# A change to a kernel

A Trainium2 kernel in Tile. Each change is traced through the code before it is run; then its result is given, and at the end why.

## The inputs

From the reference program:

~~~python
kernel_name = 'mk_flamingo_gated_d2_seqx_r4_b9f3e1'
~~~

The reference program's inputs, by name, type and shape:

~~~text
x: float32 [32, 112, 256]
ctx_512: float32 [32, 375, 128]
g_xattn: float32 [2]
g_ffn: float32 [2]
L0_xattn_Wq: float32 [256, 256]
L0_xattn_bq: float32 [256]
L0_xattn_Wk: float32 [128, 256]
L0_xattn_bk: float32 [256]
L0_xattn_Wv: float32 [128, 256]
L0_xattn_bv: float32 [256]
L0_xattn_Wo: float32 [256, 256]
L0_xattn_bo: float32 [256]
L0_ffn_wf: float32 [256, 256]
L0_ffn_uf: float32 [256, 256]
L0_ffn_bf: float32 [256]
L0_ffn_wi: float32 [256, 256]
L0_ffn_ui: float32 [256, 256]
L0_ffn_bi: float32 [256]
L0_ffn_wc: float32 [256, 256]
L0_ffn_uc: float32 [256, 256]
L0_ffn_bc: float32 [256]
L0_ffn_wo: float32 [256, 256]
L0_ffn_uo: float32 [256, 256]
L0_ffn_bo: float32 [256]
L0_ffn_in_c: float32 [256]
L1_xattn_Wq: float32 [256, 1024]
L1_xattn_Wk: float32 [128, 1024]
L1_xattn_Wv: float32 [128, 1024]
L1_xattn_Wo: float32 [1024, 256]
L1_xattn_bo: float32 [256]
L1_ffn_centroids: float32 [64, 256]
L1_ffn_expert_biases: float32 [64]
L1_ffn_Ws_up: float32 [256, 128]
L1_ffn_Ws_down: float32 [128, 256]
L1_ffn_W_up: float32 [64, 256, 128]
L1_ffn_W_down: float32 [64, 128, 256]
~~~

## The kernel

This version passes the check below. Parts that the changes do not touch are left out, as marked.

~~~python
from contextlib import ExitStack
import concourse.bass as bass
import concourse.tile as tile
from concourse import mybir
from concourse._compat import with_exitstack
from concourse.masks import make_identity
F32 = mybir.dt.float32
BF16 = mybir.dt.bfloat16
I32 = mybir.dt.int32
AF = mybir.ActivationFunctionType
ALU = mybir.AluOpType
AX = mybir.AxisListType
PSUM = bass.MemoryType.PSUM
DRAM = bass.MemoryType.DRAM
B, S, D = 32, 112, 256
LKV, DC = 375, 128
NH = 16
KC, NKC = 125, 3
G = 4
NG = B // G
GT = G * S
# ... lines 22 to 29 stand in the diff
EPS = 1e-5
REPLACED = -3.0e38
C_BQ, C_BK, C_BV, C_INC, C_BG = 0, 2, 4, 6, 8
R_BO0, R_BOF, R_BO1, R_EB, R_G = 0, 256, 512, 768, 832
NROW = 836
@with_exitstack
def flamingo_kernel(ctx: ExitStack, tc: tile.TileContext, a: dict, out: bass.AP):
    nc = tc.nc
    const = ctx.enter_context(tc.tile_pool(name="const", bufs=1))
    ident = const.tile([128, 128], F32, tag="ident", name="ident")
    make_identity(nc, ident)
    eps = const.tile([S, 1], F32, tag="eps", name="eps")
    nc.gpsimd.memset(eps, EPS)
    cols = const.tile([128, 14], F32, tag="cols", name="cols")
    nc.sync.dma_start(cols, a["cols"])
    rows = const.tile([S, NROW], F32, tag="rows", name="rows")
    nc.sync.dma_start(rows, a["rows"].partition_broadcast(S))
    tg = const.tile([S, 4], F32, tag="tg", name="tg")
    nc.scalar.activation(tg, rows[:, R_G : R_G + 4], AF.Tanh)
# ... lines 49 to 55 stand in the diff
        earlier, ones[:S, :S], [[1, S]], ALU.is_gt, 0.0, base=0, channel_multiplier=-1
# ... lines 57 to 66 stand in the diff
    nc.vector.tensor_copy(e_col, e_col32)
    place32 = const.tile([S, G, TOPK], I32, tag="place32", name="place32")
    nc.gpsimd.iota(place32, [[S * TOPK, G], [1, TOPK]], base=0, channel_multiplier=TOPK)
# ... lines 70 to 76 stand in the diff
    nc.sync.dma_start(cent, a["centT"].rearrange("(c p) e -> p c e", p=128))
    dram = ctx.enter_context(tc.tile_pool(name="dram", bufs=1, space=DRAM))
    xrows = dram.tile([E * NT, PW], F32, tag="xrows", name="xrows")
    yrows = dram.tile([NT * TOPK, D], F32, tag="yrows", name="yrows")
    def disjoint(group, ins):
        tc.declare_no_dep(ins.ins, group=group, reason="other rows")
# ... lines 83 to 88 stand in the diff
        st = small.tile([S, 6], F32, tag="bn", name=f"bn_{b}")
        nc.vector.bn_stats(st, xs[b // G][:, b % G, :])
        nc.vector.bn_aggr(stats[:, b, :], st)
    def inverse_std(tag):
        sd = small.tile([S, B], F32, tag="sd", name=f"sd_{tag}", bufs=1)
        nc.scalar.activation(sd, stats[:, :, 1], AF.Sqrt, bias=eps)
        rstd = small.tile([S, B], F32, tag="rstd", name=f"rstd_{tag}", bufs=2)
        nc.vector.reciprocal(rstd, sd)
        return rstd
    def normed_T(g, rstd, dst, psum, tag, pool=None, ptag="mm"):
        xn = (pool or work).tile([S, G, D], F32, tag="xn", name=f"xn_{tag}_{g}")
        for j in range(G):
            b = g * G + j
            nc.vector.tensor_scalar(
                xn[:, j, :], xs[g][:, j, :], stats[:, b, 0:1], rstd[:, b : b + 1],
                ALU.subtract, ALU.mult,
            )
        for c in range(2):
            pt = psum.tile([128, GT], F32, tag=ptag, name=f"ptx_{tag}_{g}_{c}")
            for j in range(G):
                nc.tensor.transpose(
                    pt[:, j * S : (j + 1) * S], xn[:, j, c * 128 : (c + 1) * 128], ident[:S, :S]
                )
            nc.vector.tensor_copy(dst[:, c, :], pt)
    def add_gated(b, branch, gate):
        xb = xs[b // G][:, b % G, :]
        nc.vector.scalar_tensor_tensor(xb, branch, tg[:, gate : gate + 1], xb, ALU.mult, ALU.add)
        row_stats(b)
    def output_rows(pools, tag, b, oT, w, nchunk, bias, gate):
        po = pools["ps_m"].tile([S, D], F32, tag="mm", name=f"po_{tag}_{b}")
        for c in range(nchunk):
            nc.tensor.matmul(
                po, oT[:, c, :], w[:, c, :], start=(c == 0), stop=(c == nchunk - 1)
            )
# ... lines 123 to 202 stand in the diff
            )
            nc.vector.tensor_tensor(
                pick, pick, w[:, j, :].unsqueeze(1).to_broadcast([S, TOPK, E]), ALU.mult
            )
            nc.vector.tensor_reduce(row[:, j, P_W : P_W + 8], pick, AX.X, ALU.add)
            nc.vector.tensor_scalar(
                row[:, j, P_SLOT : P_SLOT + 8], slots[:, j, :], -1.0, None, ALU.add
            )
            nc.vector.tensor_scalar(at[:, j, :], slots[:, j, :], -1.0, None, ALU.add)
            for k in range(TOPK):
                disjoint("xrows", nc.gpsimd.indirect_dma_start(
                    out=xrows[:, :],
                    out_offset=bass.IndirectOffsetOnAxis(ap=at[:, j, k : k + 1], axis=0),
                    in_=row[:, j, :], in_offset=None,
                    bounds_check=E * NT - 1, oob_is_err=False,
                ))
            yield
    with ExitStack() as att:
        cpool = att.enter_context(tc.tile_pool(name="ctxT", bufs=1))
        cts = [cpool.tile([DC, G, LKV], F32, tag=f"c{g}", name=f"c{g}") for g in range(NG)]
        with ExitStack() as ph:
            wp = ph.enter_context(tc.tile_pool(name="w0", bufs=1))
            wq = wp.tile([128, 2, NH, 32], F32, tag="wq", name="wq0")
            wk = wp.tile([DC, NH, 32], F32, tag="wk", name="wk0")
            wv = wp.tile([DC, 2 * D], F32, tag="wv", name="wv0")
            wo = wp.tile([128, 2, D], F32, tag="wo", name="wo0")
            with tc.tile_pool(name="w0in", bufs=1) as wi:
                wq_in = wi.tile([128, 2, D], F32, tag="wq", name="wq0_in")
                wk_in = wi.tile([DC, D], F32, tag="wk", name="wk0_in")
                nc.sync.dma_start(
                    xs[0], a["x"][0:G].rearrange("b s d -> s b d")
# ... lines 234 to 237 left out
                bq = wp.tile([128, 2, 2], F32, tag="bq", name="bq0")
                bk = wp.tile([128, 2, 2], F32, tag="bk", name="bk0")
                nc.vector.memset(bq, 0.0)
                nc.vector.memset(bk, 0.0)
                for dst, col in ((bk, C_BK), (bq, C_BQ)):
                    for i in range(4):
                        for r in range(2):
                            lo = 64 * r + 16 * i
                            nc.scalar.dma_start(
                                dst[32 * i : 32 * i + 16, :, r],
# ... lines 248 to 259 left out
            for g in range(1, NG):
                nc.sync.dma_start(
                    xs[g], a["x"][g * G : (g + 1) * G].rearrange("b s d -> s b d")
                )
                nc.sync.dma_start(cts[g], a["ctxT"][:, g * G : (g + 1) * G, :])
            one = wp.tile([128, 1], F32, tag="one", name="one0")
            nc.vector.tensor_reduce(
                one, ident.rearrange("p (a j) -> p j a", j=32)[:, 16, :], AX.X, ALU.add
# ... lines 268 to 270 left out
            nc.vector.tensor_tensor(bk4, bk4, one.to_broadcast([128, 4]), ALU.add)
            vs = []
            for i in range(2):
                v = wp.tile([KC, NKC, NH, 32], F32, tag=f"v{i}", name=f"v0_{i}")
# ... lines 275 to 283 left out
            kvp = ph.enter_context(tc.tile_pool(name="kv0", bufs=2))
            ps_s = ph.enter_context(tc.tile_pool(name="ps_s0", bufs=5, space=PSUM))
            ps_m = ph.enter_context(tc.tile_pool(name="ps_m0", bufs=3, space=PSUM))
            xTs, qps, kTs, qas, pTs, outs = {}, {}, {}, {}, {}, {}
            def rstd0(g):
                t0 = g * G
                for b in range(t0, t0 + G):
                    row_stats(b)
                rs = small.tile([S, G], F32, tag="rs", name=f"rs0_{g}")
# ... lines 293 to 295 left out
            def turned0(g, rs):
                xT = xTs[g] = kvp.tile([128, 2, GT], F32, tag="xT", name=f"xTa_{g}", bufs=1)
# ... lines 298 to 303 left out
                for c in range(2):
                    pt = ps_m.tile([128, GT], F32, tag="mm", name=f"ptx_a0_{g}_{c}")
# ... lines 306 to 314 left out
                pq = ps_m.tile([128, GT], F32, tag="mm", name=f"pq0_{g}_{i}")
# ... lines 316 to 326 left out
                pk = ps_m.tile([128, LKV], F32, tag="mm", name=f"pk0_{n}")
# ... lines 328 to 334 left out
                pv = ps_m.tile([KC, 2, NH // 2, 16], F32, tag="mm", name=f"pv0_{b}_{kc}")
# ... lines 336 to 343 left out
            def quad(n, js, m, ks):
                if 0 <= n < 4 * B:
                    b, g, j0 = n // 4, n % 4, n // 4 % G * S
# ... lines 347 to 370 left out
            def with_max(n):
                b, g, j0 = n // 4, n % 4, n // 4 % G * S
                pm = ps_m.tile([128, S], F32, tag="mm", name=f"pm0_{n}")
# ... lines 374 to 380 left out
            def values_of(n):
# ... lines 382 to 386 left out
                po = ps_m.tile([128, S], F32, tag="mm", name=f"pav0_{n}")
# ... lines 388 to 394 left out
            def divided(b):
                oU = outs[b]
                pn = ps_m.tile([S, NH, 32], F32, tag="mm", name=f"pn_{b}")
# ... lines 398 to 401 left out
                on = outs[b] = kvp.tile([S, NH, 16], F32, tag="on", name=f"on_{b}")
# ... lines 403 to 405 left out
            def turned_back(b):
                on = outs[b].rearrange("p h j -> p (h j)")
                pb = ps_m.tile([128, 2, S], F32, tag="mm", name=f"pb0_{b}")
# ... lines 409 to 423 left out
            rs = None
            for n in range(4 * B + 6):
# ... lines 426 to 436 left out
                if b // G + 1 < NG and b % G == 1 and g == 3:
                    rs = rstd0(b // G + 1)
# ... lines 439 to 448 left out
        with ExitStack() as ph:
            wp = ph.enter_context(tc.tile_pool(name="wr", bufs=1))
# ... lines 451 to 463 left out
            ps_g = ph.enter_context(tc.tile_pool(name="ps_g", bufs=2, space=PSUM))
            ps_m = ph.enter_context(tc.tile_pool(name="ps_mr", bufs=2, space=PSUM))
            rstd = inverse_std("r")
            xTs = []
            def norm_r(g):
                xT = wp.tile([128, 2, GT], F32, tag=f"xT{g}", name=f"xTr_{g}")
                normed_T(g, rstd, xT, ps_m, "r")
                xTs.append(xT)
            def from_x(t):
                ps = []
                for q in range(3):
                    pg = ps_g.tile([128, 2, S], F32, tag=f"g{q}", name=f"pg{q}_{t}")
                    for m in range(2):
                        for k in range(2):
                            nc.tensor.matmul(
                                pg[:, m, :], wg[:, k, q * D + m * 128 : q * D + m * 128 + 128],
# ... lines 480 to 482 left out
                    ps.append(pg)
                return ps
            cT = rp.tile([128, 2, S], F32, tag="c", name="c_init")
            nc.vector.tensor_copy(
                cT, cols[:, C_INC : C_INC + 2].unsqueeze(2).to_broadcast([128, 2, S])
# ... lines 488 to 490 left out
            for t in range(B):
                if t % G == 0 and t // G + 1 < NG:
                    norm_r(t // G + 1)
                gates = []
                for q in range(3):
                    for m in range(2):
                        for k in range(2):
                            nc.tensor.matmul(
                                ps[q][:, m, :],
                                ug[:, k, q * D + m * 128 : q * D + m * 128 + 128], cT[:, k, :],
                                start=False, stop=(m == 1 and k == 1), skip_group_check=True,
                            )
                    gt = rp.tile([128, 2, S], F32, tag=f"gate{q}", name=f"gate{q}_{t}")
                    for m in range(2):
                        nc.scalar.activation(
                            gt[:, m, :], ps[q][:, m, :], AF.Tanh if q == 0 else AF.Sigmoid,
                            bias=cols[:, C_BG + 2 * q + m : C_BG + 2 * q + m + 1],
                        )
                    gates.append(gt)
                if t + 1 < B:
                    ps = from_x(t + 1)
                tanh_g, sig_i, sig_f = gates
                nc.vector.tensor_tensor(tanh_g, tanh_g, sig_i, ALU.mult)
                nc.vector.tensor_tensor(sig_f, sig_f, cT, ALU.mult)
                cT = rp.tile([128, 2, S], F32, tag="c", name=f"c_{t}")
                nc.vector.tensor_tensor(cT, tanh_g, sig_f, ALU.add)
            pc = ps_m.tile([S, D], F32, tag="mm", name="pc")
            for k in range(2):
                nc.tensor.matmul(pc, cT[:, k, :], uot[:, k, :], start=(k == 0), stop=(k == 1))
            cterm = rp.tile([S, D], F32, tag="cterm", name="cterm", bufs=1)
            nc.vector.tensor_tensor(cterm, pc, rows[:, R_BOF : R_BOF + D], ALU.add)
            for t in range(B):
                po = ps_m.tile([S, D], F32, tag="mm", name=f"ph_{t}")
                for k in range(2):
                    nc.tensor.matmul(
                        po, xTs[t // G][:, k, (t % G) * S : (t % G + 1) * S], wot[:, k, :],
                        start=(k == 0), stop=(k == 1),
                    )
                h = work.tile([S, D], F32, tag="t", name=f"h_{t}")
                nc.vector.tensor_tensor(h, po, cterm, ALU.add)
                nc.scalar.activation(h, h, AF.Tanh)
                add_gated(t, h, 2)
        with ExitStack() as ph:
            wp = ph.enter_context(tc.tile_pool(name="w1", bufs=1))
            wq = wp.tile([128, 2, INNER], F32, tag="wq", name="wq1")
            wk = wp.tile([DC, INNER], F32, tag="wk", name="wk1")
            wv = wp.tile([DC, INNER], F32, tag="wv", name="wv1")
            wo = wp.tile([128, 8, D], F32, tag="wo", name="wo1")
            nc.sync.dma_start(wq, a["wq1"].rearrange("(c p) m -> p c m", p=128))
            nc.sync.dma_start(wk, a["wk1"])
            nc.sync.dma_start(wv, a["wv1"])
            nc.sync.dma_start(wo, a["wo1"].rearrange("(c p) m -> p c m", p=128))
            pp = ph.enter_context(tc.tile_pool(name="p1", bufs=2))
            kvp = ph.enter_context(tc.tile_pool(name="kv1", bufs=2))
# ... lines 545 to 554 stand in the diff
                normed_T(g, rstd, xTs[g], ps_m, "a1")
            def queries1(h, c):
                if c == 0:
                    qTs[h] = kvp.tile([128, 8, 2 * S], F32, tag="qT", name=f"qT1_{h}")
                xT, t0 = xTs[h // 2], h % 2 * 2 * S
                pq = ps_m.tile([128, 2 * S], F32, tag="mm", name=f"pq1_{h}_{c}")
                for k in range(2):
                    nc.tensor.matmul(
                        pq, wq[:, k, c * 128 : (c + 1) * 128], xT[:, k, t0 : t0 + 2 * S],
                        start=(k == 0), stop=(k == 1),
                    )
                nc.vector.tensor_scalar(qTs[h][:, c, :], pq, 0.125, None, ALU.mult)
            def keys1(n, i):
                if n >= N:
                    return
# ... lines 570 to 572 left out
                pk = ps_m.tile([128, LKV], F32, tag="mm", name=f"pk1_{n}_{i}")
# ... lines 574 to 577 left out
                nc.scalar.copy(kTs[n][:, i, :], pk)
            def values1(n, lo, m):
                if n >= N:
# ... lines 581 to 585 left out
                pv = ps_m.tile([KC, m, 256], F32, tag="mm", name=f"pv1_{n}_{lo}")
# ... lines 587 to 593 left out
                else:
                    nc.scalar.copy(vs[n][:, lo : lo + m, :], pv)
            def scores1(n):
                if n >= N:
                    return
                b, g = n // 4, n % 4
                kT, qT, j0 = kTs[n], qTs[b // 2], b % 2 * S
                p = pp.tile([S, G, LKV], F32, tag="p", name=f"p_a1_{n}")
                nmax = small.tile([S, 4], F32, tag="nmax", name=f"nmax_a1_{n}")
                tot = small.tile([S, 4], F32, tag="tot", name=f"tot_a1_{n}")
                ps[n] = p, tot
                for j in range(4):
                    i, r0 = j // 2, 64 * (j % 2)
                    sc = ps_s.tile([S, LKV], F32, tag="s", name=f"ps_a1_{n}_{j}")
                    nc.tensor.matmul(
                        sc, qT[r0 : r0 + 64, 2 * g + i, j0 : j0 + S], kT[r0 : r0 + 64, i, :],
                        start=True, stop=True,
                    )
                    nc.vector.tensor_reduce(nmax[:, j : j + 1], sc, AX.X, ALU.max, negate=True)
                    nc.scalar.activation(
                        p[:, j, :], sc, AF.Exp,
                        bias=nmax[:, j : j + 1], accum_out=tot[:, j : j + 1],
                    )
            def normal1(n):
                if n >= N:
                    return
                p, tot = ps[n]
                inv = small.tile([S, 4], F32, tag="inv", name=f"inv_a1_{n}")
                nc.vector.reciprocal(inv, tot)
                for j in range(4):
                    nc.vector.tensor_scalar(
                        p[:, j, :], p[:, j, :], inv[:, j : j + 1], None, ALU.mult
                    )
            def turn1(n, kc):
                if not 0 <= n < N:
# ... lines 629 to 632 left out
                pt = ps_m.tile([KC, 4 * S], F32, tag="mm", name=f"pt_a1_{n}_{kc}")
                for j in range(4):
                    nc.tensor.transpose(
                        pt[:, j * S : (j + 1) * S], p[:, j, kc * KC : (kc + 1) * KC],
                        ident[:S, :S],
                    )
                if kc:
                    nc.scalar.copy(pTs[n][:, kc, :], pt)
                else:
                    nc.vector.tensor_copy(pTs[n][:, kc, :], pt)
            def values_of(n):
                if not 0 <= n < N:
                    return
                b, g = n // 4, n % 4
                pT, v = pTs.pop(n), vs.pop(n)
                if g == 0:
                    outs[b] = kvp.tile([128, 8, S], F32, tag="oT", name=f"oT1_{b}")
                po = ps_m.tile([128, 2, S], F32, tag="mm", name=f"pav1_{n}")
                for i in range(2):
                    for kc in range(NKC):
                        for r in range(2):
                            j = 2 * i + r
                            nc.tensor.matmul(
                                po[64 * r : 64 * r + 64, i, :], v[:, kc, 64 * j : 64 * j + 64],
                                pT[:, kc, j * S : (j + 1) * S],
                                start=(kc == 0), stop=(kc == NKC - 1),
                            )
                nc.vector.tensor_copy(outs[b][:, 2 * g : 2 * g + 2, :], po)
            def output1(n):
                if not 0 <= n < N:
                    return
                b, g = n // 4, n % 4
                if g == 0:
                    pos[b] = ps_o.tile([S, D], F32, tag="o", name=f"po_a1_{b}")
                for c in (2 * g, 2 * g + 1):
                    nc.tensor.matmul(
                        pos[b], outs[b][:, c, :], wo[:, c, :], start=(c == 0), stop=(c == 7)
                    )
                if g == 3:
                    t = work.tile([S, D], F32, tag="t", name=f"to_a1_{b}")
# ... lines 673 to 680 stand in the diff
            turned1(0)
            for c in range(8):
                queries1(0, c)
            for i in range(2):
                keys1(0, i)
            values1(0, 0, 2)
            values1(0, 2, 1)
            for n in range(N + 3):
                scores1(n)
                values_of(n - 2)
                output1(n - 3)
                keys1(n + 1, 0)
                turn1(n - 1, 0)
                values1(n + 1, 0, 2)
                turn1(n - 1, 1)
                normal1(n)
                keys1(n + 1, 1)
                turn1(n - 1, 2)
                values1(n + 1, 2, 1)
                h, c = n // 8 + 1, n % 8
                if h < B // 2:
                    if c == 0 and h % 2 == 0:
                        turned1(h // 2)
# ... lines 704 to 722 stand in the diff
    ps_x = moe.enter_context(tc.tile_pool(name="ps_x", bufs=2, space=PSUM))
# ... lines 724 to 820 stand in the diff
            first[:, 2 * n : 2 * n + 2].unsqueeze(2).to_broadcast([128, 2, 8]), ALU.is_equal,
        )
        both = small.tile([128, 2, 2, 8], F32, tag="both", name=f"both_{n}")
        nc.vector.tensor_tensor(
# ... lines 825 to 837 stand in the diff
        for i in range(2):
            for k in range(2):
# ... lines 840 to 897 stand in the diff
        if n == 0:
            rows_in(0)
            rows_in(1)
        if n + 2 < N:
            rows_in(n + 2)
        if n < N:
            turned(n)
        if 0 <= n - 1 < N:
            up(n - 1)
        if 0 <= n - 2 < N:
            hidden_turned(n - 2)
        if 0 <= n - 3 < N:
            down(n - 3)
    order.close()
    moe.close()
    ep = ctx.enter_context(tc.tile_pool(name="sum", bufs=3))
    for b in range(B):
        y = ep.tile([S, TOPK, D], F32, tag="y8", name=f"y8_{b}")
        nc.sync.dma_start(
            y, yrows[b * S * TOPK : (b + 1) * S * TOPK, :].rearrange("(p k) d -> p k d", k=TOPK)
        )
        nc.vector.tensor_tensor(y[:, 0:4], y[:, 0:4], y[:, 4:8], ALU.add)
        nc.vector.tensor_tensor(y[:, 0:2], y[:, 0:2], y[:, 2:4], ALU.add)
        nc.vector.tensor_tensor(y[:, 0], y[:, 0], y[:, 1], ALU.add)
        xb = xs[b // G][:, b % G, :]
        nc.vector.scalar_tensor_tensor(xb, y[:, 0], tg[:, 3:4], xb, ALU.mult, ALU.add)
        if b % G == G - 1:
            g = b // G
            nc.scalar.dma_start(out[g * G : (g + 1) * G].rearrange("b s d -> s b d"), xs[g])
def kernel(**inputs):
# ... lines 928 to 937 left out
    arrays = {
# ... lines 939 to 943 left out
        "rows": np.concatenate(
# ... lines 945 to 948 left out
        "wv0": wv0.reshape(DC, 2 * D),
# ... lines 950 to 959 left out
        "ws_up": i["L1_ffn_Ws_up"],
        "ws_down": i["L1_ffn_Ws_down"],
        "w_up": i["L1_ffn_W_up"].reshape(E, 2, 128, F).transpose(2, 0, 1, 3),
# ... lines 963 to 966 left out
    aps = {
        k[3:]: nc.dram_tensor(k, v.shape, mybir.dt.from_np(v.dtype), kind="ExternalInput").ap()
        for k, v in arrays.items()
    }
    out = nc.dram_tensor("out", (B, S, D), F32, kind="ExternalOutput").ap()
# ... lines 972 to 974 left out
~~~

## The check

Each version is built for the chip and then run in the instruction-level simulator with its race detector on. The run must end, and the outputs must be finite and agree with the reference within bounds. A version can fail by a data race, a semaphore race, a deadlock, NaN or inf, wrong values, a read of memory that it has not written, or a refusal by the build. The simulator fills memory that was never written with NaN and refuses most reads of bytes that still belong to an earlier tile. Tile gives a tile its slot at its first write; tiles of one tag take their slots in the order in which the code first writes them, while other ready work may be reordered; a deadlock over slots is found when the kernel is built.

## Change 1, to the kernel above

~~~diff
--- before.py
+++ after.py
@@ -22,8 +22,7 @@
 INNER = 1024
 E, F, TOPK = 64, 128, 8
 NT = B * S
-NBLK = (NT * TOPK + 127 * E) // 128
-NBLK += NBLK % 2
+NBLK = NT * TOPK // 128
 EW = 2 * F + D
 P_SLOT, P_W, P_DST, PW = D, D + 8, D + 16, D + 24
 NOWHERE = 1.0e6
@@ -49,7 +48,7 @@
     stats = const.tile([S, B, 2], F32, tag="stats", name="stats")
     ones = const.tile([128, 128], F32, tag="ones", name="ones")
     nc.gpsimd.memset(ones, 1.0)
-    ones16 = const.tile([S, S], BF16, tag="ones16", name="ones16")
+    ones16 = const.tile([S, 128], BF16, tag="ones16", name="ones16")
     nc.gpsimd.memset(ones16, 1.0)
     earlier = const.tile([S, S], F32, tag="earlier", name="earlier")
     nc.gpsimd.affine_select(
@@ -57,10 +56,16 @@
     )
     earlier16 = const.tile([S, S], BF16, tag="earlier16", name="earlier16")
     nc.vector.tensor_copy(earlier16, earlier)
-    e_row32 = const.tile([S, E], I32, tag="e_row32", name="e_row32")
-    nc.gpsimd.iota(e_row32, [[NT, E]], base=1, channel_multiplier=0)
+    count = const.tile([128, NBLK + 1], I32, tag="count", name="count")
+    nc.gpsimd.iota(count, [[128, NBLK + 1]], base=0, channel_multiplier=0)
+    steps = const.tile([128, NBLK + 1], F32, tag="steps", name="steps")
+    nc.vector.tensor_copy(steps, count)
+    e_row32 = const.tile([128, E], I32, tag="e_row32", name="e_row32")
+    nc.gpsimd.iota(e_row32, [[NT, E]], base=0, channel_multiplier=0)
+    e_row128 = const.tile([128, E], F32, tag="e_row128", name="e_row128")
     e_row = const.tile([S, E], F32, tag="e_row", name="e_row")
-    nc.vector.tensor_copy(e_row, e_row32)
+    nc.vector.tensor_copy(e_row128, e_row32)
+    nc.vector.tensor_scalar(e_row, e_row128[:S], 1.0, None, ALU.add)
     e_col32 = const.tile([128, 1], I32, tag="e_col32", name="e_col32")
     nc.gpsimd.iota(e_col32, [[0, 1]], base=0, channel_multiplier=1)
     e_col = const.tile([128, 1], F32, tag="e_col", name="e_col")
@@ -70,7 +75,7 @@
     place = const.tile([S, G, TOPK], F32, tag="place", name="place")
     nc.vector.tensor_copy(place, place32)
     seen = const.tile([S, G + 1, E], BF16, tag="seen", name="seen")
-    nc.vector.memset(seen[:, G, :], 0.0)
+    nc.vector.memset(seen[:, 0, :], 0.0)
     half = const.tile([S, G], F32, tag="half", name="half")
     nc.gpsimd.memset(half, -0.5)
     cent = const.tile([128, 2, E], F32, tag="cent", name="cent")
@@ -83,6 +88,12 @@
         tc.add_to_no_dep_group(group, ins.ins)
     xs = [const.tile([S, G, D], F32, tag=f"x{g}", name=f"x{g}") for g in range(NG)]
     small = ctx.enter_context(tc.tile_pool(name="small", bufs=4))
+    routes = ExitStack()
+    rtp = routes.enter_context(tc.tile_pool(name="route", bufs=1, side="right"))
+    su = rtp.tile([128, 2, F], F32, tag="su", name="su")
+    nc.gpsimd.dma_start(su, a["ws_up"].rearrange("(c p) f -> p c f", p=128))
+    sdn = rtp.tile([F, D], F32, tag="sdn", name="sdn")
+    nc.gpsimd.dma_start(sdn, a["ws_down"])
     attention = ExitStack()
     work = attention.enter_context(tc.tile_pool(name="work", bufs=2))
     def row_stats(b):
@@ -123,80 +134,97 @@
         t = work.tile([S, D], F32, tag="t", name=f"to_{tag}_{b}")
         nc.vector.tensor_tensor(t, po, rows[:, bias : bias + D], ALU.add)
         add_gated(b, t, gate)
-    def route(g, pool, psum):
-        t0 = g * G
-        rs = small.tile([S, G], F32, tag="rs", name=f"rs_{g}")
-        nc.gpsimd.tensor_scalar(rs, stats[:, t0 : t0 + G, 1], EPS, None, ALU.add)
-        nc.gpsimd.tensor_tensor(rs, rs, half, ALU.pow)
-        row = pool.tile([S, G, PW], F32, tag="row", name=f"row_{g}")
-        for j in range(G):
+    routed = [0]
+    def route(t0, n, pool, psum):
+        g, j0 = t0 // G, t0 % G
+        rs = small.tile([S, n], F32, tag="rs", name=f"rs_{t0}")
+        nc.gpsimd.tensor_scalar(rs, stats[:, t0 : t0 + n, 1], EPS, None, ALU.add)
+        nc.gpsimd.tensor_tensor(rs, rs, half[:, :n], ALU.pow)
+        row = pool.tile([S, n, PW], F32, tag="row", name=f"row_{t0}")
+        for j in range(n):
             nc.vector.tensor_scalar(
-                row[:, j, :D], xs[g][:, j, :], stats[:, t0 + j, 0:1], rs[:, j : j + 1],
+                row[:, j, :D], xs[g][:, j0 + j, :], stats[:, t0 + j, 0:1], rs[:, j : j + 1],
                 ALU.subtract, ALU.mult,
             )
         nc.gpsimd.tensor_scalar(
-            row[:, :, P_DST : P_DST + 8], place, float(g * GT * TOPK), None, ALU.add
+            row[:, :, P_DST : P_DST + 8], place[:, :n], float(t0 * S * TOPK), None, ALU.add
         )
         yield
-        xT = pool.tile([128, 2, GT], F32, tag="xTr", name=f"xTr_{g}", bufs=1)
+        xT = pool.tile([128, 2, n * S], F32, tag="xTr", name=f"xTr_{t0}")
         for c in range(2):
-            pt = psum.tile([128, GT], F32, tag="mm", name=f"ptr_{g}_{c}")
-            for j in range(G):
+            pt = psum.tile([128, n * S], F32, tag="mm", name=f"ptr_{t0}_{c}")
+            for j in range(n):
                 nc.tensor.transpose(
                     pt[:, j * S : (j + 1) * S], row[:, j, c * 128 : (c + 1) * 128], ident[:S, :S]
                 )
             nc.vector.tensor_copy(xT[:, c, :], pt)
         yield
-        pa = psum.tile([S, G, E], F32, tag="mm", name=f"pa_{g}")
-        for j in range(G):
+        pa = psum.tile([S, n, E], F32, tag="mm", name=f"pa_{t0}")
+        for j in range(n):
             for k in range(2):
                 nc.tensor.matmul(
                     pa[:, j, :], xT[:, k, j * S : (j + 1) * S], cent[:, k, :],
                     start=(k == 0), stop=(k == 1),
                 )
         def mat(name, dtype=F32):
-            return pool.tile([S, G, E], dtype, tag=name, name=f"{name}_{g}", bufs=1)
+            return pool.tile([S, n, E], dtype, tag=name, name=f"{name}_{t0}")
         w, biased, rest, chosen, slot = (
             mat("w"), mat("biased"), mat("rest"), mat("chosen", BF16), mat("slot")
         )
         nc.scalar.activation(w, pa, AF.Exp, scale=-1.0)
         nc.vector.tensor_tensor(
-            biased, pa, rows[:, R_EB : R_EB + E].unsqueeze(1).to_broadcast([S, G, E]), ALU.add
+            biased, pa, rows[:, R_EB : R_EB + E].unsqueeze(1).to_broadcast([S, n, E]), ALU.add
         )
         yield
+        pu = psum.tile([F, n * S], F32, tag="mm", name=f"pu_{t0}")
+        for k in range(2):
+            nc.tensor.matmul(pu, su[:, k, :], xT[:, k, :], start=(k == 0), stop=(k == 1))
+        hs = pool.tile([F, n * S], F32, tag="hs", name=f"hs_{t0}")
+        nc.scalar.activation(hs, pu, AF.Tanh, scale=0.5)
+        nc.vector.scalar_tensor_tensor(hs, hs, 1.0, pu, ALU.add, ALU.mult)
         nc.vector.tensor_scalar(w, w, 1.0, None, ALU.add)
         nc.vector.reciprocal(w, w)
-        top = small.tile([S, G, TOPK], F32, tag="top", name=f"top_{g}")
-        for j in range(G):
+        top = small.tile([S, n, TOPK], F32, tag="top", name=f"top_{t0}")
+        for j in range(n):
             nc.vector.max(top[:, j, :], biased[:, j, :])
             nc.vector.match_replace(rest[:, j, :], top[:, j, :], biased[:, j, :], REPLACED)
         nc.vector.tensor_tensor(chosen, rest, biased, ALU.not_equal)
         nc.vector.tensor_tensor(w, w, chosen, ALU.mult)
-        nc.gpsimd.tensor_copy(seen[:, 0, :], seen[:, G, :])
-        for j in range(G):
+        nc.gpsimd.tensor_copy(seen[:, 0, :], seen[:, routed[0], :])
+        for j in range(n):
             nc.gpsimd.tensor_tensor(
                 seen[:, j + 1, :], seen[:, j, :], chosen[:, j, :], ALU.add
             )
+        routed[0] = n
         yield
-        tot = small.tile([S, G], F32, tag="wtot", name=f"wtot_{g}")
+        for j in range(0, n, 2):
+            m = min(2, n - j)
+            po = psum.tile([S, m, D], F32, tag="mm", name=f"pos_{t0}_{j}")
+            for i in range(m):
+                nc.tensor.matmul(
+                    po[:, i, :], hs[:, (j + i) * S : (j + i + 1) * S], sdn, start=True, stop=True
+                )
+            xb = xs[g][:, j0 + j : j0 + j + m, :]
+            nc.vector.scalar_tensor_tensor(xb, po, tg[:, 3:4], xb, ALU.mult, ALU.add)
+        tot = small.tile([S, n], F32, tag="wtot", name=f"wtot_{t0}")
         nc.vector.tensor_reduce(tot, w, AX.X, ALU.add)
-        nc.vector.tensor_scalar(tot, tot, 1e-8, None, ALU.add)
+        nc.vector.tensor_scalar(tot, tot, 1e-8, 2.0, ALU.add, ALU.mult)
         nc.vector.reciprocal(tot, tot)
-        nc.vector.tensor_tensor(w, w, tot.unsqueeze(2).to_broadcast([S, G, E]), ALU.mult)
-        pr = psum.tile([S, G, E], F32, tag="mm", name=f"pr_{g}")
-        for j in range(G):
+        nc.vector.tensor_tensor(w, w, tot.unsqueeze(2).to_broadcast([S, n, E]), ALU.mult)
+        pr = psum.tile([S, n, E], F32, tag="mm", name=f"pr_{t0}")
+        for j in range(n):
             nc.tensor.matmul(pr[:, j, :], earlier16, chosen[:, j, :], start=True, stop=False)
-            nc.tensor.matmul(pr[:, j, :], ones16, seen[:, j, :], start=False, stop=True)
+            nc.tensor.matmul(pr[:, j, :], ones16[:, :S], seen[:, j, :], start=False, stop=True)
         nc.vector.tensor_tensor(
-            slot, pr, e_row.unsqueeze(1).to_broadcast([S, G, E]), ALU.add
+            slot, pr, e_row.unsqueeze(1).to_broadcast([S, n, E]), ALU.add
         )
         nc.vector.tensor_tensor(slot, slot, chosen, ALU.mult)
         yield
-        slots = small.tile([S, G, TOPK], F32, tag="slots", name=f"slots_{g}")
-        at = small.tile([S, G, TOPK], I32, tag="at", name=f"at_{g}")
-        for j in range(G):
+        slots = small.tile([S, n, TOPK], F32, tag="slots", name=f"slots_{t0}")
+        at = small.tile([S, n, TOPK], I32, tag="at", name=f"at_{t0}")
+        for j in range(n):
             nc.vector.max(slots[:, j, :], slot[:, j, :])
-            pick = pool.tile([S, TOPK, E], F32, tag="pick", name=f"pick_{g}_{j}")
+            pick = pool.tile([S, TOPK, E], F32, tag="pick", name=f"pick_{t0}_{j}")
             nc.vector.tensor_tensor(
                 pick, slot[:, j, :].unsqueeze(1).to_broadcast([S, TOPK, E]),
                 slots[:, j, :].unsqueeze(2).to_broadcast([S, TOPK, E]), ALU.is_equal,
@@ -545,10 +573,11 @@
             ps_s = ph.enter_context(tc.tile_pool(name="ps_s1", bufs=4, space=PSUM))
             ps_m = ph.enter_context(tc.tile_pool(name="ps_m1", bufs=3, space=PSUM))
             ps_o = ph.enter_context(tc.tile_pool(name="ps_o1", bufs=1, space=PSUM))
-            rtp = ph.enter_context(tc.tile_pool(name="route", bufs=1))
+            nc.gpsimd.tensor_scalar(sdn, sdn, 0.5, None, ALU.mult)
             rstd = inverse_std("a1")
             xTs, qTs, kTs, vs, ps, pTs, outs, pos = {}, {}, {}, {}, {}, {}, {}, {}
             routing = []
+            parts = {**{b: G for b in range(G - 1, B - G, G)}, B - 3: 2, B - 2: 1, B - 1: 1}
             N = 4 * B
             def turned1(g):
                 xTs[g] = kvp.tile([128, 2, GT], F32, tag="xT", name=f"xTb_{g}", bufs=1)
@@ -673,8 +702,8 @@
                     nc.vector.tensor_tensor(t, pos.pop(b), rows[:, R_BO1 : R_BO1 + D], ALU.add)
                     add_gated(b, t, 1)
                     del outs[b]
-                    if b % G == G - 1:
-                        routing.append(route(b // G, rtp, ps_m))
+                    if b in parts:
+                        routing.append(route(b + 1 - parts[b], parts[b], rtp, ps_m))
             ph.enter_context(tc.manual_schedule(engines={
                 nc.tensor.engine, nc.vector.engine, nc.scalar.engine,
             }))
@@ -704,19 +733,16 @@
                     queries1(h, c)
                 for r in routing:
                     next(r, None)
-            for _ in routing[-1]:
-                pass
+            for r in routing[-2:]:
+                for _ in r:
+                    pass
     attention.close()
     moe = ExitStack()
     wp = moe.enter_context(tc.tile_pool(name="we", bufs=1))
-    su = wp.tile([128, 2, F], F32, tag="su", name="su")
-    sdn = wp.tile([F, D], F32, tag="sdn", name="sdn")
-    nc.sync.dma_start(su, a["ws_up"].rearrange("(c p) f -> p c f", p=128))
-    nc.sync.dma_start(sdn, a["ws_down"])
     wall = wp.tile([128, E * EW], F32, tag="wall", name="wall")
     w_of = wall.rearrange("p (e c) -> p e c", c=EW)
     for i in range(0, E, 8):
-        nc.scalar.dma_start(
+        nc.sync.dma_start(
             w_of[:, i : i + 8, : 2 * F], a["w_up"][:, i : i + 8].rearrange("p e k f -> p e (k f)")
         )
         nc.scalar.dma_start(w_of[:, i : i + 8, 2 * F :], a["w_down"][:, i : i + 8])
@@ -724,97 +750,84 @@
     ps_h = moe.enter_context(tc.tile_pool(name="ps_h", bufs=2, space=PSUM))
     ps_v = moe.enter_context(tc.tile_pool(name="ps_v", bufs=2, space=PSUM))
     ps_y = moe.enter_context(tc.tile_pool(name="ps_y", bufs=2, space=PSUM))
-    w_at = wp.tile([128, NBLK], I32, tag="w_at", name="w_at")
-    x_at = wp.tile([128, NBLK], I32, tag="x_at", name="x_at")
-    first = wp.tile([128, NBLK], F32, tag="first", name="first")
-    nowhere = wp.tile([128, NBLK], F32, tag="nowhere", name="nowhere")
-    tables = ExitStack()
-    ep = tables.enter_context(tc.tile_pool(name="tables", bufs=1))
-    count = ep.tile([128, NBLK], I32, tag="count", name="count")
-    nc.gpsimd.iota(count, [[128, NBLK]], base=0, channel_multiplier=0)
-    steps = ep.tile([128, NBLK], F32, tag="steps", name="steps")
-    nc.vector.tensor_copy(steps, count)
-    pc = ps_x.tile([E, 1], F32, tag="x", name="pc_n")
-    nc.tensor.matmul(pc, seen[:, G, :], ones16[:, 0:1], start=True, stop=True)
-    n_e = ep.tile([E, 1], F32, tag="n_e", name="n_e")
-    nc.vector.tensor_copy(n_e, pc)
-    above = ep.tile([E, NT // 128], F32, tag="above", name="above", bufs=1)
-    nc.vector.tensor_scalar(above, steps[:E, : NT // 128], n_e, None, ALU.is_lt)
-    blocks = ep.tile([E, 1], F32, tag="blocks", name="blocks", bufs=1)
-    nc.vector.tensor_reduce(blocks, above, AX.X, ALU.add)
-    pb = ps_x.tile([E, 1], F32, tag="x", name="pb_before")
-    nc.tensor.matmul(pb, earlier[:E, :E], blocks, start=True, stop=True)
-    before = ep.tile([E, 2], F32, tag="before", name="before", bufs=1)
-    nc.vector.tensor_copy(before[:, 0:1], pb)
-    nc.vector.tensor_tensor(before[:, 1:2], before[:, 0:1], blocks, ALU.add)
-    nc.vector.tensor_scalar(before, before, 128.0, None, ALU.mult)
-    is_e = ep.tile([E, NBLK], F32, tag="is_e", name="is_e", bufs=1)
-    past = ep.tile([E, NBLK], F32, tag="past", name="past", bufs=1)
-    nc.vector.tensor_scalar(is_e, steps[:E], before[:, 0:1], None, ALU.is_ge)
-    nc.vector.tensor_scalar(past, steps[:E], before[:, 1:2], None, ALU.is_ge)
-    nc.vector.tensor_tensor(is_e, is_e, past, ALU.subtract)
-    base = ep.tile([E, 4], F32, tag="base", name="base")
-    nc.vector.tensor_scalar(base[:, 0:1], e_col[:E], float(EW), None, ALU.mult)
-    nc.vector.tensor_scalar(base[:, 1:2], e_col[:E], float(NT), None, ALU.mult)
-    nc.vector.tensor_copy(base[:, 2:3], before[:, 0:1])
-    nc.vector.tensor_copy(base[:, 3:4], n_e)
-    of = []
-    for i in range(4):
-        wide = ep.tile([E, 128], F32, tag=f"wide{i}", name=f"wide_{i}")
-        nc.vector.tensor_scalar(wide, ones[:E], base[:, i : i + 1], None, ALU.mult)
-        pg = ps_x.tile([128, NBLK], F32, tag="x", name=f"pg_{i}")
-        nc.tensor.matmul(pg, wide, is_e, start=True, stop=True)
-        if i == 0:
-            nc.vector.tensor_copy(w_at, pg)
-        else:
-            t = ep.tile([128, NBLK], F32, tag=f"of{i}", name=f"of_{i}")
-            nc.vector.tensor_copy(t, pg)
-            of.append(t)
-    region, start, n_of = of
-    nc.vector.tensor_tensor(start, steps, start, ALU.subtract)
-    nc.vector.tensor_scalar(first, n_of, -128.0, None, ALU.add)
-    nc.vector.tensor_tensor(first, first, start, ALU.min)
-    nc.vector.tensor_scalar(first, first, 0.0, None, ALU.max)
-    pos = ep.tile([128, NBLK], F32, tag="pos", name="pos")
-    nc.vector.tensor_scalar(pos, first, e_col, None, ALU.add)
-    nc.vector.tensor_tensor(first, first, region, ALU.add)
-    nc.vector.tensor_copy(x_at, first)
-    nc.vector.tensor_scalar(first, first, e_col, None, ALU.add)
-    nc.vector.tensor_tensor(start, pos, start, ALU.is_lt)
-    nc.vector.tensor_tensor(nowhere, pos, n_of, ALU.is_ge)
-    nc.vector.tensor_tensor(nowhere, nowhere, start, ALU.max)
-    nc.vector.tensor_scalar(nowhere, nowhere, NOWHERE + 1, -1.0, ALU.mult, ALU.add)
-    tables.close()
-    shared = ExitStack()
-    ep = shared.enter_context(tc.tile_pool(name="shared", bufs=2))
-    rstd = inverse_std("e")
-    for g in range(NG):
-        xT = ep.tile([128, 2, GT], F32, tag="xT", name=f"xTe_{g}", bufs=1)
-        normed_T(g, rstd, xT, ps_x, "e", ep, "x")
-        pu = ps_h.tile([F, GT], F32, tag="h", name=f"pu_{g}")
-        for k in range(2):
-            nc.tensor.matmul(pu, su[:, k, :], xT[:, k, :], start=(k == 0), stop=(k == 1))
-        h = ep.tile([F, GT], F32, tag="hs", name=f"hs_{g}")
-        nc.scalar.activation(h, pu, AF.Sigmoid)
-        nc.vector.tensor_tensor(h, pu, h, ALU.mult)
-        for j in range(0, G, 2):
-            po = ps_y.tile([S, 2, D], F32, tag="y", name=f"pos_{g}_{j}")
-            for i in range(2):
-                nc.tensor.matmul(
-                    po[:, i, :], h[:, (j + i) * S : (j + i + 1) * S], sdn, start=True, stop=True
-                )
-            xb = xs[g][:, j : j + 2, :]
-            nc.vector.scalar_tensor_tensor(xb, po, tg[:, 3:4], xb, ALU.mult, ALU.add)
-    shared.close()
-    ep = moe.enter_context(tc.tile_pool(name="blocks", bufs=2))
+    w_at = wp.tile([1, NBLK], I32, tag="w_at", name="w_at")
+    x_at = wp.tile([1, NBLK], I32, tag="x_at", name="x_at")
+    first = wp.tile([128, E + NBLK], F32, tag="first", name="first")
+    nowhere = wp.tile([128, E + NBLK], F32, tag="nowhere", name="nowhere")
+    own = wp.tile([128, E + NBLK, 2], F32, tag="own", name="own")
+    dst32 = wp.tile([128, E + NBLK], I32, tag="dst32", name="dst32")
+    total = seen[:, routed[0], :]
+    with tc.tile_pool(name="tables", bufs=1) as ep:
+        pc = ps_x.tile([E, 1], F32, tag="x", name="pc_n")
+        nc.tensor.matmul(pc, total, ones16[:, 0:1], start=True, stop=True)
+        n_e = ep.tile([E, 1], F32, tag="n_e", name="n_e")
+        nc.vector.tensor_copy(n_e, pc)
+        pn = ps_x.tile([128, E], F32, tag="x", name="pn_e")
+        nc.tensor.matmul(pn, ones16, total, start=True, stop=True)
+        nc.vector.tensor_scalar(nowhere[:, :E], pn, e_col, None, ALU.is_le)
+        nc.vector.tensor_scalar(first[:, :E], e_row128, e_col, None, ALU.add)
+        above = ep.tile([E, NT // 128 - 1], F32, tag="above", name="above")
+        nc.vector.tensor_scalar(above, steps[:E, 1 : NT // 128], n_e, None, ALU.is_lt)
+        blocks = ep.tile([E, 1], F32, tag="blocks", name="blocks")
+        nc.vector.tensor_reduce(blocks, above, AX.X, ALU.add)
+        pb = ps_x.tile([E, 1], F32, tag="x", name="pb_before")
+        nc.tensor.matmul(pb, earlier[:E, :E], blocks, start=True, stop=True)
+        before = ep.tile([E, 2], F32, tag="before", name="before")
+        nc.vector.tensor_copy(before[:, 0:1], pb)
+        nc.vector.tensor_tensor(before[:, 1:2], before[:, 0:1], blocks, ALU.add)
+        nc.vector.tensor_scalar(before, before, 128.0, None, ALU.mult)
+        is_e = ep.tile([E, NBLK], F32, tag="is_e", name="is_e")
+        past = ep.tile([E, NBLK], F32, tag="past", name="past")
+        nc.vector.tensor_scalar(is_e, steps[:E, :NBLK], before[:, 0:1], None, ALU.is_ge)
+        nc.vector.tensor_scalar(past, steps[:E, :NBLK], before[:, 1:2], None, ALU.is_ge)
+        nc.vector.tensor_tensor(is_e, is_e, past, ALU.subtract)
+        base = ep.tile([E, 4], F32, tag="base", name="base")
+        nc.vector.tensor_scalar(base[:, 0:1], e_col[:E], float(EW), None, ALU.mult)
+        nc.vector.tensor_scalar(base[:, 1:2], e_col[:E], float(NT), None, ALU.mult)
+        nc.vector.tensor_copy(base[:, 2:3], before[:, 0:1])
+        nc.vector.tensor_copy(base[:, 3:4], n_e)
+        of = []
+        for i in range(4):
+            wide = ep.tile([E, 128], F32, tag=f"wide{i}", name=f"wide_{i}")
+            nc.vector.tensor_scalar(wide, ones[:E], base[:, i : i + 1], None, ALU.mult)
+            pg = ps_x.tile([128, NBLK], F32, tag="x", name=f"pg_{i}")
+            nc.tensor.matmul(pg, wide, is_e, start=True, stop=True)
+            if i == 0:
+                nc.vector.tensor_copy(w_at, pg[0:1, :])
+            else:
+                t = ep.tile([128, NBLK], F32, tag=f"of{i}", name=f"of_{i}")
+                nc.vector.tensor_copy(t, pg)
+                of.append(t)
+        region, start, n_of = of
+        nc.vector.tensor_tensor(start, steps[:, 1:], start, ALU.subtract)
+        at = first[:, E:]
+        nc.vector.tensor_scalar(at, n_of, -128.0, None, ALU.add)
+        nc.vector.tensor_tensor(at, at, start, ALU.min)
+        nc.vector.tensor_scalar(at, at, 0.0, None, ALU.max)
+        pos = ep.tile([128, NBLK], F32, tag="pos", name="pos")
+        nc.vector.tensor_scalar(pos, at, e_col, None, ALU.add)
+        nc.vector.tensor_tensor(at, at, region, ALU.add)
+        nc.vector.tensor_copy(x_at, at[0:1, :])
+        nc.vector.tensor_scalar(at, at, e_col, None, ALU.add)
+        nc.vector.tensor_tensor(start, pos, start, ALU.is_lt)
+        nc.vector.tensor_tensor(nowhere[:, E:], pos, n_of, ALU.is_ge)
+        nc.vector.tensor_tensor(nowhere[:, E:], nowhere[:, E:], start, ALU.max)
+        nc.vector.tensor_scalar(nowhere, nowhere, NOWHERE + 1, -1.0, ALU.mult, ALU.add)
+    routes.close()
+    ep = moe.enter_context(tc.tile_pool(name="blocks", bufs=2, side="right"))
     live = {}
     def rows_in(n):
         x = ep.tile([128, 2, PW], F32, tag="xblk", name=f"xblk_{n}", bufs=4)
         for i in range(2):
-            at = nc.sync.value_load(
-                x_at[0:1, 2 * n + i : 2 * n + i + 1], min_val=0, max_val=E * NT - 128
-            )
-            nc.sync.dma_start(x[:, i, :], xrows[bass.ds(at, 128), :])
+            e = 2 * n + i
+            if e < E:
+                at = e * NT
+                nc.sync.dma_start(x[:, i, :], xrows[at : at + 128, :])
+            else:
+                at = nc.sync.value_load(
+                    x_at[0:1, e - E : e - E + 1], min_val=0, max_val=E * NT - 128
+                )
+                nc.sync.dma_start(x[:, i, :], xrows[bass.ds(at, 128), :])
         mine = small.tile([128, 2, 8], F32, tag="mine", name=f"mine_{n}")
         nc.vector.tensor_tensor(
             mine, x[:, :, P_SLOT : P_SLOT + 8],
@@ -825,13 +838,13 @@
             both, x[:, :, P_W : P_W + 16].rearrange("p i (a k) -> p i a k", k=8),
             mine.unsqueeze(2).to_broadcast([128, 2, 2, 8]), ALU.mult,
         )
-        own = small.tile([128, 2, 2], F32, tag="own", name=f"own_{n}", bufs=8)
-        nc.vector.tensor_reduce(own, both, AX.X, ALU.add)
+        nc.vector.tensor_reduce(own[:, 2 * n : 2 * n + 2, :], both, AX.X, ALU.add)
         dst = small.tile([128, 2], F32, tag="dst", name=f"dst_{n}")
-        nc.vector.tensor_tensor(dst, own[:, :, 1], nowhere[:, 2 * n : 2 * n + 2], ALU.max)
-        dst32 = small.tile([128, 2], I32, tag="dst32", name=f"dst32_{n}", bufs=8)
-        nc.vector.tensor_scalar(dst32, dst, NOWHERE, None, ALU.min)
-        live[n] = [x, own, dst32]
+        nc.vector.tensor_tensor(
+            dst, own[:, 2 * n : 2 * n + 2, 1], nowhere[:, 2 * n : 2 * n + 2], ALU.max
+        )
+        nc.vector.tensor_scalar(dst32[:, 2 * n : 2 * n + 2], dst, NOWHERE, None, ALU.min)
+        live[n] = [x]
     def turned(n):
         x = live[n][0]
         px = ps_x.tile([128, 2, 2, 128], F32, tag="x", name=f"px_{n}")
@@ -840,58 +853,68 @@
                 nc.tensor.transpose(px[:, i, k, :], x[:, i, k * 128 : (k + 1) * 128], ident)
         xT = ep.tile([128, 2, 2, 128], F32, tag="xbT", name=f"xbT_{n}")
         nc.scalar.copy(xT, px)
-        live[n].append(xT)
+        live[n] = [xT]
     def up(n):
-        own, xT = live[n][1], live[n][3]
+        xT = live[n][0]
         ph = ps_h.tile([128, 2, F], F32, tag="h", name=f"ph_{n}")
         ats = []
         for i in range(2):
+            e = 2 * n + i
+            if e < E:
+                for k in range(2):
+                    nc.tensor.matmul(
+                        ph[:, i, :], w_of[:, e, k * F : (k + 1) * F], xT[:, i, k, :],
+                        start=(k == 0), stop=(k == 1),
+                    )
+                ats.append(e * EW + 2 * F)
+                continue
             at = nc.tensor.value_load(
-                w_at[0:1, 2 * n + i : 2 * n + i + 1], min_val=0, max_val=(E - 1) * EW
-            )
-            ats.append(at)
+                w_at[0:1, e - E : e - E + 1], min_val=0, max_val=(E - 1) * EW
+            )
+            ats.append(at + 2 * F)
             for k in range(2):
                 nc.tensor.matmul(
                     ph[:, i, :], xT[:, i, k, :], wall[:, bass.ds(at + k * F, F)],
                     start=(k == 0), stop=(k == 1),
                 )
-        s = ep.tile([128, 2, F], F32, tag="s", name=f"s_{n}")
-        nc.scalar.activation(s, ph, AF.Sigmoid)
         h = ep.tile([128, 2, F], F32, tag="h", name=f"h_{n}")
-        for i in range(2):
-            nc.vector.scalar_tensor_tensor(
-                h[:, i, :], ph[:, i, :], own[:, i, 0:1], s[:, i, :], ALU.mult, ALU.mult
-            )
-        live[n] += [h, ats]
+        nc.scalar.activation(h, ph, AF.Tanh, scale=0.5)
+        nc.vector.scalar_tensor_tensor(h, h, 1.0, ph, ALU.add, ALU.mult)
+        live[n] = [h, ats]
     def hidden_turned(n):
-        h = live[n][4]
+        if 2 * n < E:
+            return
+        h = live[n][0]
         pv = ps_v.tile([F, 2, 128], F32, tag="v", name=f"pv_{n}")
         for i in range(2):
             nc.tensor.transpose(pv[:, i, :], h[:, i, :], ident)
         hT = ep.tile([F, 2, 128], F32, tag="hT", name=f"hT_{n}")
         nc.vector.tensor_copy(hT, pv)
-        live[n].append(hT)
+        live[n][0] = hT
     def down(n):
-        _, _, dst32, _, _, ats, hT = live.pop(n)
+        hT, ats = live.pop(n)
         py = ps_y.tile([128, 2, D], F32, tag="y", name=f"py_{n}")
         for i in range(2):
             nc.tensor.matmul(
-                py[:, i, :], hT[:, i, :], wall[:, bass.ds(ats[i] + 2 * F, D)],
-                start=True, stop=True,
+                py[:, i, :], hT[:, i, :], wall[:, bass.ds(ats[i], D)], start=True, stop=True
             )
         y = ep.tile([128, 2, D], F32, tag="yblk", name=f"yblk_{n}", bufs=4)
-        if n % 2:
-            nc.scalar.copy(y, py)
-        else:
-            nc.vector.tensor_copy(y, py)
+        nc.scalar.activation(
+            y[:, 0, :], py[:, 0, :], AF.Copy, scale=own[:, 2 * n, 0:1]
+        )
+        nc.vector.tensor_scalar(
+            y[:, 1, :], py[:, 1, :], own[:, 2 * n + 1, 0:1], None, ALU.mult
+        )
         for i in range(2):
             disjoint("yrows", nc.gpsimd.indirect_dma_start(
                 out=yrows[:, :],
-                out_offset=bass.IndirectOffsetOnAxis(ap=dst32[:, i : i + 1], axis=0),
+                out_offset=bass.IndirectOffsetOnAxis(
+                    ap=dst32[:, 2 * n + i : 2 * n + i + 1], axis=0
+                ),
                 in_=y[:, i, :], in_offset=None,
                 bounds_check=NT * TOPK - 1, oob_is_err=False,
             ))
-    N = NBLK // 2
+    N = (E + NBLK) // 2
     order = ExitStack()
     order.enter_context(tc.manual_schedule(engines={nc.tensor.engine, nc.sync.engine}))
     for n in range(N + 3):
~~~

### Trace

1. The hunks, in the diff's order.
 - `NBLK` becomes 28672 // 128 = 224.
 - `ones16` widens to [S, 128]. `count`, `steps` and `e_row128` are new in `const`, and the `seen` memset moves to row 0.
 - A pool `route` (`bufs=1`, right side) is opened early and holds `su` and `sdn`.
 - `route(t0, n, ...)` takes a variable number of batches. It adds the shared expert, and it drops explicit `bufs=1` on some tags.
 - `sdn` is halved on GpSimd. `parts` maps the closing batch to a group size, and two generators are drained at the end instead of one.
 - The MoE weights move queue, and the tables are rebuilt with E static blocks followed by 224 dynamic ones.
 - `own` and `dst32` become whole tables, `up` gains a static path, and `down` applies the scaling.

2. Block arithmetic. `steps` holds 128k for k = 0..224. `above` compares `steps[:E, 1 : NT // 128]`, which is 27 columns, so `blocks` = ceil(n/128) − 1 for n > 0. The sum is at most 224 because the n total 28672. For dynamic blocks, `steps[:, 1:]` minus 128·before gives 128·(local + 1), so local block 0 starts at row 128, after the static block. Its clamp is n − 128, and rows below the nominal start go to `nowhere`. A trailing block gets n_of = 0, and `is_ge` marks every row. Dispatch covers each row once.

3. Static slots. `first[:, :E]` is e·NT + p. A written slot is `e_row` (e·NT + 1) plus rank, then −1, so the two agree. `nowhere[:, :E]` is `pn <= e_col`, true for p ≥ n_e. `pn` comes from `ones16` [112, 128] against `total` [112, 64], giving [128, 64], which fits a bank. Could an expert with n_e < 128 read unwritten rows? The old clamp `max(first, 0)` read the same rows 0..127 in that case, so the exposure is unchanged; the drawn counts are not printed. `(E + NBLK) // 2` is 144 pairs, and E = 64 is even, so no pair mixes static and dynamic.

4. Orientation in `up`. The static path takes lhsT `w_of[:, e, k*F...]` [128, F] and rhs xT [128, tokens], so `ph` is [F, tokens] and needs no turn. `hidden_turned` returns when 2n < E, and `down` then uses h as `hT`. `ats` holds e·EW + 2F, the w_down columns. The dynamic path still turns h. The factor closes too: (tanh(x/2) + 1)·x = 2·x·sigmoid(x). The 2 is removed by `2.0` in `tot` for the experts and by the halving of `sdn` for the shared one. ScalarE and VectorE read `py`, and GpSimd touches only SBUF. This closes.

5. `sdn` order. The GpSimd DMA writes `sdn`, the GpSimd multiply updates it in place, and later matmuls read it. All three are tracked through one tile, so their order is generated.

6. Coverage by `parts`. `range(3, 28, 4)` gives 3, 7, ..., 27 with 4 each, then 29:2, 30:1, 31:1. The starts are 0, 4, ..., 24, 28, 30, 31, which cover all 32 batches. For t0 = 30, g = 7 and j0 = 2. The indices are right.

7. Timing of generators. `output1(n - 3)` appends when n − 3 = 4b + 3, so at iteration n = 4b + 6. Each iteration then ends with `for r in routing: next(r, None)`. A generator has five leading stages (row, xT, scores, seen, slot), then one stage per j.
 - b = 3: appended at 18, stages at 18..22, j stages at 23..26. The next, b = 7, is appended at 34. No overlap.
 - b = 27: 114..118, j stages at 119..122.
 - b = 29 (n = 2): 122..126, j stages at 127 and 128. At 122 the older generator is earlier in `routing`, so its j = 3 code precedes the new row write.
 - b = 30 (n = 1): stage 1 at 126, stage 5 at 130, its j stage in the drain.
 - b = 31: stage 1 at 130, the rest in the drain.

8. `seen` under this overlap. b = 29 sets `routed[0]` = 2 at 125 and reads `seen` for `pr` at 126. b = 30 copies `seen[:, 2]` to row 0 at 129, after that read. b = 31's copy comes in the drain, after b = 30's `pr` at 130. The prefix sums stay right.

9. Tag `row` under the same overlap: does one slot suffice? `rtp` is opened with `bufs=1`, and `row = pool.tile([S, n, PW], F32, tag="row", ...)` gives no `bufs`, so all row tiles share one slot whatever their n.
 - At iteration 126 the b = 30 generator runs stage 1: `nc.vector.tensor_scalar(row[:, j, :D], ...)` is the first write of `row_30`. It needs the slot of `row_28`.
 - `row_28` is still in use. At 127 and 128 the b = 29 generator runs `nc.vector.tensor_reduce(row[:, j, P_W : P_W + 8], ...)` and the `P_SLOT` write, followed by eight scatters with `in_=row[:, j, :]`. Its release depends on all of these.

10. Can the scheduler sidestep it by delaying the `row_30` write? The loop runs under `tc.manual_schedule(engines={nc.tensor.engine, nc.vector.engine, nc.scalar.engine})`, and VectorE is in that set. Its instructions are kept as written, so the `row_30` write at 126 stands ahead of the `row_28` writes at 127 and 128. The write waits for a release, the release waits for scatters, the scatters wait for VectorE instructions behind the waiting one. GpSimd's `P_DST` write to `row_30` offers no way out, as it needs the same slot. That is a cycle.

11. The same pattern recurs: `row_31` is first written at 130, while the final j stage of b = 30, which writes and scatters `row_30`, comes only in the drain loop. The old groups of four were 16 iterations apart and took nine stages, so they never met this.

12. Other tags of that pool, briefly. `xTr` of b = 30 is written at 127; the last read of xT by b = 29 is `pu` at 125. `w` of b = 30 is written at 128, after b = 29's j = 1 code in the same iteration. `hs` of b = 30 comes at 129, after the `sdn` matmuls of b = 29 at 126. Only `row` crosses within the loop.

13. Forecast. The block tables, orientation, scaling and prefix counts hold. The single `row` slot is wanted by `row_30` before `row_28` can be given up, on an engine kept in written order. Nothing depends on data or timing, so the build should report a deadlock over slots before any simulation.

Verdict before the run: it deadlocks (chance of passing: 6 in 100).

### Result

The version deadlocked.

~~~text
DeadlockException: Deadlock detected!
Tile row_30_22596 (needed by I-22598, InstTensorScalarPtr from kernel.py::149) is waiting for a slot of tag 'row' of pool 'route' (bufs=1); all of that tag's slots are held by row_28_22226.
Tile pt_a1_126_2_22654 (needed by I-22655, InstMatmult from kernel.py::664) is waiting for a slot of tag 'mm' of pool 'ps_m1' (bufs=3); all of that tag's slots are held by pav1_125_22618, pt_a1_126_0_22636, pt_a1_126_1_22642.
If the tiles on a line above must be live at the same time, raise bufs= for their tag or give some of them another tag.
  line 995, in kernel: with tile.TileContext(nc) as tc:
~~~

## Trying a fix

Steps 9 and 10 found this: `row_30`, blocked at line 149, needs the one `row` slot held by `row_28`; step 11 covers `row_31`. Line 664's `pt_a1_126_2` is stuck behind that VectorE queue. The repair must finish one generator before starting the next.

~~~diff
--- before.py
+++ after.py
@@ -732,7 +732,7 @@
                         turned1(h // 2)
                     queries1(h, c)
-                for r in routing:
-                    next(r, None)
-            for r in routing[-2:]:
+                while routing and next(routing[0], 0) == 0:
+                    routing.pop(0)
+            for r in routing:
                 for _ in r:
                     pass
~~~

A stage yields None, so the while loop stops; only an exhausted generator is popped. Batch group 28 then runs at 123 to 129, group 30 starts at 130, and the drain finishes 30 before 31. Every `row` is scattered before the next is first written, and no SBUF is added. The `seen` order stays serial. What remains is the untested rest of the change: the static blocks and the scaled copies. Chance of passing: 77 in 100.

The patched version passed the check.

The run confirms that advancing one generator at a time builds and passes the check; the patched version was not run on a chip. The patch cures the fault. "The repair must finish one generator" is too strong: a separate slot for `row_30` would also end the wait, space permitting. Given up are the overlaps at 122, at 126 to 128 and at 130, and most in-loop stages of the last two groups; group 28 starts a trip later.

## Why change 1 failed

One slot can serve two generators only if, on an engine kept in written order, the later one's first write does not stand ahead of an instruction that the earlier one's release waits for. It applies here through `rtp`'s `bufs=1`, the `row` tile without `bufs` of its own, and `nc.vector.engine` in `tc.manual_schedule`. The change starts group 30 four trips after group 28, which takes seven stages. Before the change, groups of four were 16 trips apart and took nine stages, so their row tiles never crossed.

On a chip. The build stops while the instructions are being ordered, so no program exists and nothing reaches a chip.

The trace in hindsight. The forecast was right. Steps 9 and 10 decided it: the single `row` slot, wanted at 126, held until 128, with VectorE in written order. The message names the same pair.

Step 3 is false for one case: "read the same rows 0..127" holds for counts of 1 to 127, but not for 0. The old `above` gave an expert with no rows no block, and spare blocks fell on region 0; the new static block reads every expert's first 128 rows. The counts are not printed, and the patched version keeps those lines. Step 1 is too broad on the queues: `w_up`, `su` and `sdn` move, but the `w_down` load stays on `nc.scalar`.

Step 11's second crossing, `row_31` at 130 before `row_30` is done, was not reached by the first run. In the patched version the `row_31` generator starts only in the drain, after that of `row_30` has ended.

To carry over. When generators advanced once per trip share a one-slot tag, and a change shortens the gap between their starts, compare that gap with the number of trips from the earlier generator's start to its tile's last use, on engines kept in written order.
